# A change to a kernel

A Trainium2 kernel in raw Bass. Each change is traced through the code before it is run; then its result is given, and at the end why.

## The inputs

The reference program's inputs, by name, type and shape:

~~~text
x: float32 [16, 128, 256]
ctx_1024: float32 [16, 128, 256]
L0_xattn_Wq: float32 [256, 256]
L0_xattn_bq: float32 [256]
L0_xattn_Wk: float32 [256, 256]
L0_xattn_bk: float32 [256]
L0_xattn_Wv: float32 [256, 256]
L0_xattn_bv: float32 [256]
L0_xattn_Wo: float32 [256, 256]
L0_xattn_bo: float32 [256]
L0_ffn_wr: float32 [256, 8]
L0_ffn_br: float32 [8]
L0_ffn_w1: float32 [8, 256, 1024]
L0_ffn_b1: float32 [8, 1024]
L0_ffn_w2: float32 [8, 1024, 256]
L0_ffn_b2: float32 [8, 256]
~~~

## The kernel

This version passes the check below. Parts that the changes do not touch are left out, as marked.

~~~python
from contextlib import ExitStack
import concourse.bass as bass
from concourse import mybir
ALU = mybir.AluOpType
ACT = mybir.ActivationFunctionType
AX_X = mybir.AxisListType.X
F32 = mybir.dt.float32
F16 = mybir.dt.float16
BF16 = mybir.dt.bfloat16
I32 = mybir.dt.int32
def cross_attention_moe_kernel(nc, x, ctxT, wqT, bqT, wkT, bkT, wvT, bv, woT, bo, wr, br, w1, b1T, w2, b2, out):
    NB, S, D = x.shape
    P = 128
    KC = D // P
    HEADS = 16
    HD = D // HEADS
    HG = P // HD
    E, _, F = w1.shape
    FC = F // P
    NTOK = NB * S
    TILES = NTOK // P
    SLOTS = (NTOK + E * (P - 1)) // P
    SLOTS_W = SLOTS + SLOTS % 2
    EPS = 1e-5
    SCALE = float(HD) ** -0.5
    OUT_OF_BOUNDS = 2 * NTOK
    Y_RING = 3
    STRIP = 32
    STRIPS = P // STRIP
    PAIR = STRIP // HD
    RECORDS = 3
    AHEAD = 6
    FIRST = 10
# ... lines 34 to 40 stand in the diff
        def sb(name, shape, dt=F32):
            return ctx.enter_context(nc.sbuf_tensor(name, shape, dt))
# ... lines 43 to 47 left out
        gathered = sb("gathered", [P, SLOTS, 2 * D])
        xeT = sb("xeT", [P, 2, KC, P])
# ... lines 50 to 58 left out
        warm = sb("warm", [P, 1])
# ... lines 60 to 65 left out
        before = sb("before", [P, P], F16)
# ... lines 67 to 73 left out
        minus_half = sb("minus_half", [P, 1])
        tok_i = sb("tok_i", [P, NB], I32)
        tok1 = sb("tok1", [P, NB])
# ... lines 77 to 86 left out
        ones_pair = sb("ones_pair", [P, PAIR, STRIP])
# ... lines 88 to 94 left out
        probsT = sb("probsT", [P, STRIPS, KC * PAIR, P])
# ... lines 96 to 104 left out
        logits = sb("logits", [P, NB, E])
        best = sb("best", [P, NB])
# ... lines 107 to 112 stand in the diff
        place_hot = inputs[:, 2 * NB * D:2 * NB * D + NB * P // 2].bitcast(F16).rearrange("p (b k) -> p b k", k=P)
        hit = sb("hit", [P, NB, LATE])
        chosen = sb("chosen", [P, NB, LATE], F16)
        one_col = sb("one_col", [P, 1])
        PAD = E
        n_i = sb("n_i", [P, E], I32)
        n_sh = sb("n_sh", [P, E], I32)
        tiles = sb("tiles", [P, E])
        used = sb("used", [P, E + 1])
        used_16 = sb("used_16", [P, E])
        gap = sb("gap", [P, E])
        ends = sb("ends", [P, 4, PAD + E])
        slot_i = sb("slot_i", [P, SLOTS_W], I32)
        slot_f = sb("slot_f", [P, SLOTS_W])
        passed, passed_gap = (sb(n, [P, LATE, E]) for n in ("passed", "passed_gap"))
        slot_e = sb("slot_e", [P, SLOTS_W])
        slot_sum = sb("slot_sum", [P, SLOTS_W])
        slot_e_i = sb("slot_e_i", [P, SLOTS_W], I32)
        late_f = sb("late_f", [P, LATE])
        late_used = sb("late_used", [P, LATE])
        slot_code = sb("slot_code", [P, SLOTS_W])
        ids = sb("ids", [P, SLOTS_W])
        ids_pad = sb("ids_pad", [P, SLOTS_W])
        gather_i = sb("gather_i", [P, SLOTS_W], I32)
        scatter_i = sb("scatter_i", [P, SLOTS_W], I32)
        banks = [psum(f"bank{i}", [P, 512]) for i in range(8)]
        S_BANK, U_BANK, K_BANK, M_BANK, V_BANK = banks[0:4], banks[4], banks[5], banks[6], banks[7]
        H_BANK, Y_BANK = (banks[0:2], banks[4:6]), banks[2:4]
        records = nc.dram_tensor("records", [NTOK, 2 * D], F32).ap()
        names = """consts_pool masks_done wq_in wk_in wv_in wo_in wr_in bias_in w2_in b2_in bv_in bk_in bq_in
            bv_rep_done bv_ready bo_done ln1_stats ln1_aggr ln1_root xn_done xb_done xT_ready xT_taken q_ready q_taken qa_done
# ... lines 144 to 150 stand in the diff
        GROUPS = ((0, 1), (1, 2), (2, 4), (4, 8), (8, 12), (12, 16))
        group_of = [next(i for i, (lo, hi) in enumerate(GROUPS) if lo <= b < hi) for b in range(NB)]
        x_in = [sem(f"x_in{i}") for i in range(len(GROUPS))]
        ctx_in = [sem(f"ctx_in{i}") for i in range(len(GROUPS))]
        record_out = [sem(f"record_out{i}") for i in range(RECORDS)]
# ... lines 156 to 162 stand in the diff
            if n > 0:
                eng.wait_ge(sm[name], min(n, NB))
        block = ctx.enter_context(nc.Block())
        @block.sync
        def _(sp):
            def load_x(i):
                lo, hi = GROUPS[i]
                sp.dma_start(x_all[:, lo:hi], x[lo:hi].rearrange("b p d -> p b d")).then_inc(x_in[i], 16)
            def load_ctx(i):
                lo, hi = GROUPS[i]
                sp.dma_start(ctx_all[:, lo:hi].rearrange("p b c s -> p (b c) s"),
                             ctxT[lo:hi].rearrange("b (c p) s -> p (b c) s", p=P)).then_inc(ctx_in[i], 16)
# ... lines 175 to 192 left out
            for i in range(3, len(GROUPS)):
                load_x(i)
# ... lines 195 to 201 stand in the diff
            with nc.sync.register("slot_expert_sp") as reg:
                def load_up_weights(s):
                    sp.reg_load(reg, slot_e_i[0:1, s:s + 1])
# ... lines 205 to 207 left out
                    sp.dma_start(w1_slot[:, s % 2], w1[bass.ds(e, 1)].rearrange("o (c p) f -> p (o c) f", p=P))\
                        .then_inc(w1_in[s % 2], 16)
# ... lines 210 to 216 stand in the diff
                for s in range(EARLY, SLOTS):
                    load_up_weights(s)
        @block.gpsimd
        def _(pool):
            g = nc.gpsimd
            g.memset(ident[:], 0.0)
            g.memset(minus_half[:], -0.5)
            g.iota(iota_part_i[:], pattern=[[1, 1]], base=0, channel_multiplier=1).then_inc(sm["consts_pool"], 1)
            pool.wait_ge(sm["consts_pool"], 1)
            g.affine_select(out=ident[:], in_=ident[:], compare_op=ALU.not_equal, fill=1.0, base=0,
                            pattern=[[-1, P]], channel_multiplier=1).then_inc(sm["consts_pool"], 1)
            def attention_constants():
# ... lines 229 to 236 left out
                g.memset(ends[:], 0.0).then_inc(sm["consts_pool"], 1)
            def routing_constants():
# ... lines 239 to 246 left out
                g.iota(slot_i[:], pattern=[[1, SLOTS_W]], base=0, channel_multiplier=0).then_inc(sm["consts_pool"], 1)
# ... lines 248 to 252 left out
                g.tensor_copy(slot_f[:], slot_i[:]).then_inc(sm["consts_pool"], 1)
            def inverse_root(b, mean_var, spread, minus, root, step, aggr, steps, last):
                pool.wait_ge(sm[aggr], b + 1)
                if b >= 2:
                    pool.wait_ge(sm[last], b - 1)
                i = b % 2
                g.tensor_scalar(minus[:, i:i + 1], mean_var[:, i, 0:1], -1.0, 0.0, ALU.mult, ALU.add)
                g.tensor_scalar(spread[:, i:i + 1], mean_var[:, i, 1:2], EPS, 1.0, ALU.add, ALU.mult).then_inc(sm[steps], 1)
                pool.wait_ge(sm[steps], 6 * b + 1)
                g.tensor_tensor(root[:, i:i + 1], spread[:, i:i + 1], minus_half[:], ALU.pow).then_inc(sm[steps], 1)
                pool.wait_ge(sm[steps], 6 * b + 2)
                g.tensor_tensor(step[:, 0:1], root[:, i:i + 1], root[:, i:i + 1], ALU.mult).then_inc(sm[steps], 1)
                pool.wait_ge(sm[steps], 6 * b + 3)
                g.tensor_tensor(step[:, 1:2], step[:, 0:1], spread[:, i:i + 1], ALU.mult).then_inc(sm[steps], 1)
                pool.wait_ge(sm[steps], 6 * b + 4)
                g.tensor_scalar(step[:, 2:3], step[:, 1:2], -0.5, 1.5, ALU.mult, ALU.add).then_inc(sm[steps], 1)
                pool.wait_ge(sm[steps], 6 * b + 5)
                g.tensor_tensor(root[:, i:i + 1], root[:, i:i + 1], step[:, 2:3], ALU.mult).then_inc(sm[steps], 1)
                pool.wait_ge(sm[steps], 6 * b + 6)
            def normalize_x(b):
                inverse_root(b, mean_var1, spread1, minus1, root1, step1, "ln1_aggr", "ln1_root", "xn_done")
                wait_for(pool, "xT_ready", b - 1)
                g.tensor_scalar(xn[:, b % 2], x_all[:, b], minus1[:, b % 2:b % 2 + 1], root1[:, b % 2:b % 2 + 1],
                                ALU.add, ALU.mult).then_inc(sm["xn_done"], 1)
            def normalize_x1(b):
                inverse_root(b, mean_var2, spread2, minus2, root2, step2, "ln2_aggr", "ln2_root", "xn2_done")
                r = record[:, b % RECORDS]
                g.tensor_scalar(r[:, D:2 * D], r[:, 0:D], minus2[:, b % 2:b % 2 + 1], root2[:, b % 2:b % 2 + 1],
                                ALU.add, ALU.mult).then_inc(sm["xn2_done"], 1)
            def own_queries(b):
                pool.wait_ge(sm["q_taken"], b + 1)
                wait_for(pool, "st_ready", b - 1)
                for i in range(PAIR):
                    ins = g.tensor_scalar(q_pair[:, b % 2, i].rearrange("p c s -> p (c s)"),
                                          q_whole[:, b % 2].rearrange("p c s -> p (c s)"), own_top[:, i:i + 1], 0.0,
                                          ALU.mult, ALU.add)
                ins.then_inc(sm["qa_done"], 1)
            def add_bo(b):
# ... lines 291 to 293 left out
                g.tensor_tensor(x_all[:, b], x_all[:, b], bo_all[:], ALU.add).then_inc(sm["xb_done"], 1)
# ... lines 295 to 297 left out
            normalize_x(1)
            pool.wait_ge(sm["masks_done"], 5)
# ... lines 300 to 305 stand in the diff
                for b in range(mid, hi):
# ... lines 307 to 313 stand in the diff
                    .then_inc(y_out[s % Y_RING], 16)
            def gather(s):
                rows = records[0:FIRST * P, :] if s < EARLY else records[:, :]
                g.indirect_dma_start(out=gathered[:, s], out_offset=None, in_=rows,
                                     in_offset=bass.IndirectOffsetOnAxis(ap=gather_i[:, s:s + 1], axis=0))\
                    .then_inc(gathered_in[s], 16)
            def wait_records(n):
                for i in range(RECORDS):
                    pool.wait_ge(record_out[i], 16 * ((n - 1 - i) // RECORDS + 1))
# ... lines 323 to 345 stand in the diff
            for s in range(SLOTS):
                scatter(s)
                if s + EARLY + AHEAD < SLOTS:
                    gather(s + EARLY + AHEAD)
            for i in range(Y_RING):
                pool.wait_ge(y_out[i], 16 * ((SLOTS - 1 - i) // Y_RING + 1))
        @block.scalar
        def _(act):
            a = nc.scalar
            def rep(v, n):
                return v.rearrange("(o n) -> o n", o=1).broadcast_to([P, n])
# ... lines 357 to 359 left out
            act.dma_start(br_sb[:], rep(br, E)).then_inc(sm["bias_in"], 16)
            act.dma_start(b1_sb[:], b1T).then_inc(sm["bias_in"], 16)
# ... lines 362 to 368 stand in the diff
                wait_for(act, "st_ready", b - 1)
                for c in range(KC):
                    for i in range(PAIR):
                        ins = a.activation(k_pair[:, b % 2, c, i], K_BANK[:, P * c:P * (c + 1)], ACT.Identity,
                                           scale=own[:, i:i + 1], bias=bk_pair[:, i, c:c + 1])
                ins.then_inc(sm["k_taken"], 1)
            def take_v(b):
                act.wait_ge(sm["v_ready"], b + 1)
                wait_for(act, "av_ready", b - 1)
                strips = v_pair[:, b % 2].rearrange("p c j m d -> p (c j) m d")
                for i in range(PAIR):
                    ins = a.copy(strips[:, :, PAIR - i], V_BANK[:, 0:D].rearrange("p (r e d) -> p r e d", e=PAIR, d=HD)[:, :, i])
                ins.then_inc(sm["v_taken"], 1)
            def take_xT(b):
                act.wait_ge(sm["xT_ready"], b + 1)
                wait_for(act, "q_ready", b)
                a.copy(xnT[:], M_BANK[:, D:2 * D].rearrange("p (c s) -> p c s", c=KC)).then_inc(sm["xT_taken"], 1)
            def exps(b):
                act.wait_ge(sm["st_ready"], b + 1)
                wait_for(act, "av_ready", b)
                for j in range(STRIPS):
                    ins = a.activation(probsT[:, j].rearrange("p h k -> p (h k)"), S_BANK[j][:], ACT.Exp, scale=SCALE)
                ins.then_inc(sm["exp_done"], 1)
            def take_x2T(b):
                act.wait_ge(sm["x2T_ready"], b + 1)
                wait_for(act, "xT_ready", b + 6)
                wait_for(act, "logits_ready", b)
                a.copy(x2T[:], M_BANK[:, 0:D].rearrange("p (c s) -> p c s", c=KC)).then_inc(sm["x2T_taken"], 1)
            def take_q(b):
# ... lines 398 to 402 left out
                ins.then_inc(sm["q_taken"], 1)
# ... lines 404 to 415 left out
            def gelu(s, half, reg):
# ... lines 417 to 419 left out
                act.wait_ge(sm["hT_ready"], s * 2 + half + 1)
                for c in range(half * 4, half * 4 + 4):
# ... lines 422 to 431 stand in the diff
                exps(b)
                if b == 0:
                    take_v(1)
                    take_xT(2)
                elif live(b + 2):
                    take_q(b + 2)
                if live(b - 2):
# ... lines 439 to 459 stand in the diff
                gelu(2, 1, reg)
                act.wait_ge(sm["slots_done"], 2)
                for s in range(EARLY, SLOTS):
                    a.reg_load(reg, slot_e_i[0:1, s:s + 1])
# ... lines 464 to 466 left out
        def _(dve):
            v = nc.vector
            def masks():
                dve.wait_ge(sm["consts_pool"], 1)
                v.tensor_scalar(strip_i[:], iota_part_i[:], STRIP - 1, None, ALU.bitwise_and).then_inc(sm["masks_done"], 1)
# ... lines 472 to 481 left out
                v.tensor_tensor(own_top[:], own[:], top[:], ALU.add).then_inc(sm["masks_done"], 1)
# ... lines 483 to 486 left out
            def spread_bv():
                dve.wait_ge(sm["bv_in"], 16)
                v.tensor_copy(bv_rep[:], bv_col[:].unsqueeze(2).broadcast_to([P, KC, P])).then_inc(sm["bv_rep_done"], 1)
# ... lines 490 to 496 left out
            def stats_x1(b):
                dve.wait_ge(sm["x1_done"], b + 1)
# ... lines 499 to 510 left out
            def shift_queries(b):
                dve.wait_ge(sm["nm_ready"], b + 1)
                dve.wait_ge(sm["qa_done"], b + 1)
                for i in range(PAIR):
                    mine = q_pair[:, b % 2, i].rearrange("p c s -> p (c s)")
                    ins = v.scalar_tensor_tensor(out=mine, in0=M_BANK[:, 0:D], scalar=top[:, i:i + 1], in1=mine,
                                                 op0=ALU.mult, op1=ALU.add)
                ins.then_inc(sm["q2_done"], 1)
            def weigh(b):
                dve.wait_ge(sm["av_ready"], b + 1)
                v.reciprocal(recips[:], U_BANK[:, D:2 * D]).then_inc(sm["recip_done"], 1)
# ... lines 522 to 525 left out
            def residual(b):
# ... lines 527 to 530 left out
                v.tensor_tensor(record[:, b % RECORDS, 0:D], U_BANK[:, 0:D], x_all[:, b], ALU.add).then_inc(sm["x1_done"], 1)
# ... lines 532 to 538 left out
            def link(ins):
                n[0] += 1
                ins.then_inc(sm["table"], 1)
                dve.wait_ge(sm["table"], n[0])
            def choose(stage):
                lo, hi, _ = STAGES[stage]
# ... lines 545 to 547 left out
                dve.wait_ge(sm["logits_taken"], hi)
                link(v.tensor_tensor(logits[:, lo:hi], logits[:, lo:hi], br_sb[:].unsqueeze(1).broadcast_to(by_expert), ALU.add))
                link(v.tensor_reduce(best[:, lo:hi], logits[:, lo:hi], AX_X, ALU.max))
                link(v.tensor_tensor(keyed[:, lo:hi], logits[:, lo:hi], best[:, lo:hi].unsqueeze(2).broadcast_to(by_expert),
                                     ALU.is_equal))
                link(v.tensor_tensor(keyed[:, lo:hi], keyed[:, lo:hi], rev[:].unsqueeze(1).broadcast_to(by_expert), ALU.mult))
                link(v.tensor_reduce(key[:, lo:hi], keyed[:, lo:hi], AX_X, ALU.max))
                v.tensor_tensor(onehot[:, lo:hi], keyed[:, lo:hi], key[:, lo:hi].unsqueeze(2).broadcast_to(by_expert),
                                ALU.is_equal).then_inc(sm["onehot_done"], 1)
                dve.wait_ge(sm["onehot_done"], stage + 1)
                link(v.tensor_scalar(e_code[:, lo:hi], key[:, lo:hi], -float(TILES), float(E * TILES), ALU.mult, ALU.add))
# ... lines 559 to 566 stand in the diff
                link(v.tensor_reduce(rank[:, lo:hi], ranked[:, lo:hi], AX_X, ALU.add))
                link(v.tensor_copy(rank_i[:, lo:hi], rank[:, lo:hi]))
# ... lines 569 to 575 stand in the diff
                by_place = [P, mid - lo, P]
                v.tensor_tensor(place_hot[:, lo:mid], iota_row[:].unsqueeze(1).broadcast_to(by_place),
                                place[:, lo:mid].unsqueeze(2).broadcast_to(by_place), ALU.is_equal)\
                    .then_inc(sm["place_hot_dve"], 1)
# ... lines 580 to 595 stand in the diff
                                     ends[:, 3, PAD:].unsqueeze(1).broadcast_to(by_slot), ALU.is_ge))
                v.tensor_reduce(slot_e[:, first:last], past, AX_X, ALU.add)
                link(v.tensor_tensor(past_gap, past, gap[:].unsqueeze(1).broadcast_to(by_slot), ALU.mult))
                link(v.tensor_reduce(slot_sum[:, first:last], past_gap, AX_X, ALU.add))
                v.tensor_scalar(slot_e_i[:, first:last], slot_e[:, first:last], float(E - 1), None, ALU.min)\
# ... lines 601 to 606 stand in the diff
                link(v.tensor_scalar(used_16[:], used[:, 1:E + 1], float(TILES), None, ALU.add))
                link(v.tensor_scalar(late_f[:], slot_f[:, EARLY:SLOTS], -float(EARLY), None, ALU.add))
                link(v.tensor_scalar(late_used[:], late_f[:], used[:, 0:1], None, ALU.add))
            def choose_tokens(stage):
# ... lines 611 to 666 stand in the diff
                    v.tensor_copy(xeT[:, s % 2], V_BANK[:, 0:D].rearrange("p (c s) -> p c s", c=KC))\
                        .then_inc(sm["xeT_taken"], 1)
                def add_b2(s):
                    v.reg_load(reg, slot_e_i[0:1, s:s + 1])
                    e = nc.s_assert_within(v.snap(reg), 0, E - 1)
                    dve.wait_ge(gathered_in[s], 16)
                    v.tensor_tensor(gathered[:, s, 0:D], gathered[:, s, 0:D], b2_sb[:, bass.ds(e * D, D)], ALU.add)\
                        .then_inc(sm["b2_done"], 1)
                def finish(s):
# ... lines 676 to 678 left out
                        dve.wait_ge(y_out[s % Y_RING], s // Y_RING * 16)
                    v.tensor_tensor(y_sb[:, s % Y_RING], gathered[:, s, 0:D], Y_BANK[s % 2][:, 0:D], ALU.add)\
# ... lines 681 to 699 stand in the diff
                take_xe(3)
                add_b2(3)
                finish(2)
                take_xe(4)
                for s in range(EARLY, SLOTS):
                    if s + 2 < SLOTS:
                        take_xe(s + 2)
                    if s + 1 < SLOTS:
# ... lines 708 to 710 left out
        def _(pe):
            t = nc.tensor
            def scores(b):
                pe.wait_ge(sm["q_taken"], b + 1)
                pe.wait_ge(sm["k_taken"], b + 1)
                wait_for(pe, "exp_done", b)
                for c in range(KC):
                    for j in range(STRIPS):
                        rows = slice(STRIP * j, STRIP * (j + 1))
# ... lines 720 to 725 stand in the diff
                wait_for(pe, "x1_done", b)
# ... lines 727 to 729 left out
                for c in range(KC):
                    for i in range(PAIR):
                        for j in range(STRIPS):
# ... lines 733 to 750 stand in the diff
            def project_k(b):
                if b == 0:
# ... lines 753 to 759 stand in the diff
                                       start=(c == 0), stop=(c == KC - 1))
                ins.then_inc(sm["k_ready"], 1)
            def turn_peaks(b):
# ... lines 763 to 765 left out
                for c in range(KC):
                    ins = t.transpose(M_BANK[:, P * c:P * (c + 1)], peaks[:, c], ident[:])
                ins.then_inc(sm["nm_ready"], 1)
            def project_v(b):
                if b == 0:
                    pe.wait_ge(sm["wv_in"], 16)
                wait_for(pe, "q_taken", b + 1)
# ... lines 773 to 793 left out
            def turn_x1(b):
                pe.wait_ge(sm["xn2_done"], b + 1)
                wait_for(pe, "q2_done", b + 3)
                wait_for(pe, "xT_taken", b + 5)
                wait_for(pe, "x2T_taken", b)
                for c in range(KC):
                    ins = t.transpose(M_BANK[:, P * c:P * (c + 1)], record[:, b % RECORDS, D + P * c:D + P * (c + 1)], ident[:])
                ins.then_inc(sm["x2T_ready"], 1)
            def project_q(b):
# ... lines 803 to 805 left out
                wait_for(pe, "v_taken", b)
                wait_for(pe, "q_taken", b)
# ... lines 808 to 812 left out
            def project_o(b):
                pe.wait_ge(sm["o_done"], b + 1)
                for c in range(KC):
                    ins = t.matmul(U_BANK[:, 0:D], oT[:, c], wo_sb[:, c], start=(c == 0), stop=(c == KC - 1))
                ins.then_inc(sm["y_ready"], 1)
# ... lines 818 to 829 left out
            def count_ranks(stage, bank):
                lo, hi, _ = STAGES[stage]
                m = hi - lo
                pe.wait_ge(sm["onehot_done"], stage + 1)
                t.matmul(bank[:, 0:(m + 1) * E], before[:], onehot[:, lo:hi + 1].rearrange("p b e -> p (b e)"), start=True, stop=False)
                for b in range(hi):
                    later = max(b + 1 - lo, 0)
                    ins = t.matmul(bank[:, later * E:(m + 1) * E], ones[:],
                                   onehot[:, b:b + 1].broadcast_to([P, m + 1 - later, E]), start=False, stop=(b == hi - 1))
                ins.then_inc(sm["rank_ready"], 1)
# ... lines 840 to 846 stand in the diff
                for b in range(hi):
                    ins = t.matmul(bank[:, 0:last - first], place_hot[:, b], chosen[:, b, 0:last - first],
                                   start=(b == 0), stop=(b == hi - 1))
# ... lines 850 to 855 stand in the diff
                if b == 1:
                    project_q(2)
                if live(b - 1):
# ... lines 859 to 886 stand in the diff
                    turn_x(2)
                    project_bv()
                elif live(b + 3):
# ... lines 890 to 903 stand in the diff
                for c in range(KC):
                    ins = t.transpose(V_BANK[:, P * c:P * (c + 1)], gathered[:, s, D + P * c:D + P * (c + 1)], ident[:])
                ins.then_inc(sm["xeT_ready"], 1)
            def up(s, halves=(0, 1)):
                if halves[0] == 0:
                    pe.wait_ge(w1_in[s % 2], (s // 2 + 1) * 16)
# ... lines 910 to 917 stand in the diff
                for f in range(halves[0] * 4, halves[-1] * 4 + 4):
                    for c in range(KC):
                        ins = t.matmul(H_BANK[s % 2][f // 4][:, P * (f % 4):P * (f % 4 + 1)],
                                       w1_slot[:, s % 2, c, P * f:P * (f + 1)], xeT[:, s % 2, c],
                                       start=(c == 0), stop=(c == KC - 1))
                    if f % 4 == 3:
                        ins.then_inc(sm["hT_ready"], 1)
            def down(s, reg, halves=(0, 1)):
                if halves[0] == 0:
                    t.reg_load(reg, slot_e_i[0:1, s:s + 1])
# ... lines 928 to 939 left out
            with nc.tensor.register("slot_expert_0") as reg0, nc.tensor.register("slot_expert_1") as reg1:
                pe.wait_ge(sm["w2_in"], 16 * E)
# ... lines 942 to 958 stand in the diff
                down(2, reg0)
                turn_xe(3)
                up(3)
                turn_xe(4)
                for s in range(EARLY, SLOTS):
                    if s + 1 < SLOTS:
                        up(s + 1)
                    if s + 2 < SLOTS:
                        turn_xe(s + 2)
                    down(s, (reg0, reg1)[s % 2])
def kernel(x, ctx_1024, L0_xattn_Wq, L0_xattn_bq, L0_xattn_Wk, L0_xattn_bk, L0_xattn_Wv, L0_xattn_bv, L0_xattn_Wo,
# ... lines 970 to 974 left out
    E, F = np.asarray(L0_ffn_b1).shape
# ... lines 976 to 993 left out
~~~

## The check

Each version is built for the chip and then run in the instruction-level simulator with its race detector on. The run must end, and the outputs must be finite and agree with the reference within bounds. A version can fail by a data race, a semaphore race, a deadlock, NaN or inf, wrong values, a read of memory that it has not written, or a refusal by the build. The simulator fills memory that was never written with NaN and refuses most reads of bytes that still belong to an earlier tile. The race detector takes semaphore waits and drains, with what follows from them, as order. Queue order serves between TensorE's matmuls and transposes, except in the row-tile case below; on another engine it does not order a compute instruction's write after an earlier compute instruction's read, whatever the distance. It also counts as data races, when nothing orders them, two engines on one PSUM bank and 32-partition quadrant, reads included; two matmuls from different row tiles of one tiling mode into one bank and quadrant; and two Pool instructions in which different Q7 cores both read or both write the same 16 partitions, the cores being counted from each operand's start partition. A wait on an engine's compute instruction covers its earlier compute instructions. Most reads of SBUF or PSUM bytes last written under another tensor's name are refused, padding included.

## Change 1, to the kernel above

~~~diff
--- before.py
+++ after.py
@@ -34,7 +34,6 @@
     EARLY = 3
     LATE = SLOTS - EARLY
     WARM = 20
-    LAST = NB + 4
     assert FIRST * P - E * (P - 1) > (EARLY - 1) * P
     assert S == P and D == KC * P and E * TILES == P
     with ExitStack() as ctx:
@@ -107,6 +106,8 @@
         keyed = sb("keyed", [P, NB, E])
         key = sb("key", [P, NB])
         onehot = sb("onehot", [P, NB + 1, E], F16)
+        early_ranks = sb("early_ranks", [P, (FIRST + 1) * E])
+        fold_4, fold_2 = sb("fold_4", [P, EARLY, E // 2]), sb("fold_2", [P, EARLY, E // 4])
         ranked = sb("ranked", [P, NB, E])
         rank, place, e_code, code = (sb(n, [P, NB]) for n in ("rank", "place", "e_code", "code"))
         rank_i, tile_i, place_i = (sb(n, [P, NB], I32) for n in ("rank_i", "tile_i", "place_i"))
@@ -144,7 +145,7 @@
             k_ready k_taken v_ready v_taken s_ready max_done nm_ready q2_done st_ready exp_done av_ready recip_done o_done
             y_ready x1_done ln2_stats ln2_aggr ln2_root xn2_done x2T_ready x2T_taken logits_ready logits_taken
             onehot_done rank_ready rank_taken places_done place_hot_dve place_hot_pool chosen_done table
-            ids_ready ids_taken index_done slots_done
+            table_pool rank_saved tiles_done codes_done ids_ready ids_taken gather_ready scatter_ready slots_done
             xeT_ready xeT_taken hT_ready gelu_done ye_ready ye_done
             b2_done""".split()
         sm = {n: sem(n) for n in names}
@@ -156,7 +157,8 @@
         w1_in = [sem("w1_in0"), sem("w1_in1")]
         gathered_in = [sem(f"gathered_in{i}") for i in range(SLOTS)]
         y_out = [sem(f"y_out{i}") for i in range(Y_RING)]
-        STAGES = ((0, FIRST, 6), (FIRST, NB, 13))
+        STAGES = ((0, FIRST, FIRST), (FIRST, NB, 13))
+        RANKS, IDS = (K_BANK[:, D + P:], M_BANK), (V_BANK, M_BANK)
         def live(b):
             return 0 <= b < NB
         def wait_for(eng, name, n):
@@ -195,7 +197,7 @@
                 load_ctx(i)
             sp.dma_start(b2_sb[:], b2.rearrange("(o n) -> o n", o=1).broadcast_to([P, E * D])).then_inc(sm["b2_in"], 16)
             load_down_weights(0)
-            for b in range(FIRST + 3):
+            for b in range(FIRST + 2):
                 save_record(b)
                 if b + 1 < E:
                     load_down_weights(b + 1)
@@ -210,7 +212,7 @@
                 sp.wait_ge(sm["slots_done"], 1)
                 load_up_weights(0)
                 load_up_weights(1)
-                for b in range(FIRST + 3, NB):
+                for b in range(FIRST + 2, NB):
                     save_record(b)
                 load_up_weights(2)
                 sp.wait_ge(sm["slots_done"], 2)
@@ -300,6 +302,42 @@
             own_queries(0)
             normalize_x(2)
             routing_constants()
+            n_pool = [0]
+            def link(ins):
+                n_pool[0] += 1
+                ins.then_inc(sm["table_pool"], 1)
+                pool.wait_ge(sm["table_pool"], n_pool[0])
+            def fold(out, in_):
+                link(g.tensor_tensor(fold_4[:], in_[:, :, 0:4], in_[:, :, 4:8], ALU.add))
+                link(g.tensor_tensor(fold_2[:], fold_4[:, :, 0:2], fold_4[:, :, 2:4], ALU.add))
+                link(g.tensor_tensor(out, fold_2[:, :, 0], fold_2[:, :, 1], ALU.add))
+            def name_early_slots():
+                by_slot = [P, EARLY, E]
+                index = slot_f[:, 0:EARLY]
+                past, past_gap = passed[:, 0:EARLY], passed_gap[:, 0:EARLY]
+                pool.wait_ge(sm["tiles_done"], 1)
+                g.tensor_scalar(gap[:], tiles[:], -1.0, float(TILES), ALU.mult, ALU.add)
+                link(g.tensor_tensor(ends[:, 0, PAD:], tiles[:], used[:, 0:E], ALU.subtract))
+                for k, shift in enumerate((1, 2, 4)):
+                    link(g.tensor_tensor(ends[:, k + 1, PAD:], ends[:, k, PAD:], ends[:, k, PAD - shift:PAD + E - shift], ALU.add))
+                for s in range(EARLY):
+                    ins = g.tensor_scalar(past[:, s], ends[:, 3, PAD:], float(s), 1.0, ALU.is_le, ALU.mult)
+                link(ins)
+                fold(slot_e[:, 0:EARLY], past)
+                g.tensor_scalar(slot_e_i[:, 0:EARLY], slot_e[:, 0:EARLY], float(E - 1), 0.0, ALU.min, ALU.add)\
+                    .then_inc(sm["slots_done"], 1)
+                link(g.tensor_tensor(past_gap, past, gap[:].unsqueeze(1).broadcast_to(by_slot), ALU.mult))
+                fold(slot_sum[:, 0:EARLY], past_gap)
+                link(g.tensor_tensor(slot_code[:, 0:EARLY], slot_sum[:, 0:EARLY], index, ALU.add))
+            def choose_early_tokens():
+                by_slot = [P, FIRST, EARLY]
+                pool.wait_ge(sm["codes_done"], 1)
+                for s in range(EARLY):
+                    ins = g.tensor_scalar(hit[:, 0:FIRST, s], code[:, 0:FIRST], slot_code[:, s:s + 1], one_col[:],
+                                          ALU.is_equal, ALU.mult)
+                link(ins)
+                g.tensor_tensor(chosen[:, 0:FIRST, 0:EARLY], hit[:, 0:FIRST, 0:EARLY],
+                                tok1[:, 0:FIRST].unsqueeze(2).broadcast_to(by_slot), ALU.mult).then_inc(sm["chosen_done"], 1)
             def place_rows(stage):
                 lo, hi, mid = STAGES[stage]
                 pool.wait_ge(sm["places_done"], stage + 1)
@@ -307,7 +345,7 @@
                     g.tensor_scalar(place_hot[:, b], iota_row[:], place[:, b:b + 1], one_col[:], ALU.is_equal, ALU.mult)\
                         .then_inc(sm["place_hot_pool"], 1)
             def scatter(s):
-                pool.wait_ge(sm["index_done"], 2 if s < EARLY else 4)
+                pool.wait_ge(sm["scatter_ready"], 1 if s < EARLY else 2)
                 pool.wait_ge(sm["ye_done"], s + 1)
                 g.indirect_dma_start(out=out[:, :], out_offset=bass.IndirectOffsetOnAxis(ap=scatter_i[:, s:s + 1], axis=0),
                                      in_=y_sb[:, s % Y_RING], in_offset=None, bounds_check=NTOK - 1, oob_is_err=False)\
@@ -323,23 +361,25 @@
             for b in range(NB):
                 if live(b + 3):
                     normalize_x(b + 3)
+                if b == FIRST + 4:
+                    name_early_slots()
+                    choose_early_tokens()
+                if b == FIRST + 5:
+                    pool.wait_ge(sm["ids_taken"], 1)
+                    link(g.tensor_scalar(gather_i[:, 0:EARLY], ids[:, 0:EARLY], -1.0, 0.0, ALU.add, ALU.max))
+                    wait_records(FIRST)
+                    pool.wait_ge(sm["x1_done"], 2 * EARLY)
+                    for s in range(EARLY):
+                        gather(s)
                 if live(b - 2):
                     normalize_x1(b - 2)
                 if live(b + 1):
                     own_queries(b + 1)
                 add_bo(b)
-                if b == NB - 2:
-                    place_rows(0)
-            pool.wait_ge(sm["index_done"], 1)
-            wait_records(FIRST)
-            pool.wait_ge(sm["x1_done"], 2 * EARLY)
-            gather(0)
-            gather(1)
             normalize_x1(NB - 2)
-            gather(2)
             normalize_x1(NB - 1)
             place_rows(1)
-            pool.wait_ge(sm["index_done"], 3)
+            pool.wait_ge(sm["gather_ready"], 1)
             wait_records(NB)
             for s in range(EARLY, EARLY + AHEAD):
                 gather(s)
@@ -362,7 +402,7 @@
             act.dma_start(bv_col[:], bv.rearrange("(c p) -> p c", p=P), allow_slow_non_contiguous=True).then_inc(sm["bv_in"], 16)
             def take_logits(b):
                 act.wait_ge(sm["logits_ready"], b + 1)
-                bank = K_BANK[:, 0:E] if b < NB - 1 else M_BANK[:, D:D + E]
+                bank = (K_BANK if b < NB - 1 else M_BANK)[:, D:D + E]
                 a.copy(logits[:, b], bank).then_inc(sm["logits_taken"], 1)
             def take_k(b):
                 act.wait_ge(sm["k_ready"], b + 1)
@@ -422,10 +462,21 @@
                     ins = a.activation(hT[:, s % 2, c], H_BANK[s % 2][c // 4][:, P * (c % 4):P * (c % 4 + 1)], ACT.Gelu,
                                        bias=b1_sb[:, bass.ds(e * FC + c, 1)])
                 ins.then_inc(sm["gelu_done"], 1)
+            def take_xe(s):
+                act.wait_ge(sm["xeT_ready"], s + 1)
+                a.copy(xeT[:, s % 2], V_BANK[:, 0:D].rearrange("p (c s) -> p c s", c=KC)).then_inc(sm["xeT_taken"], 1)
             for b in range(NB):
                 if b == 1:
                     take_q(2)
                     take_xT(3)
+                if live(b - 3):
+                    take_logits(b - 3)
+                if b == FIRST + 3:
+                    act.wait_ge(sm["rank_ready"], 1)
+                    a.copy(early_ranks[:], RANKS[0][:, 0:(FIRST + 1) * E]).then_inc(sm["rank_saved"], 1)
+                if b == FIRST + 5:
+                    act.wait_ge(sm["ids_ready"], 1)
+                    a.copy(ids[:, 0:EARLY], IDS[0][:, 0:EARLY]).then_inc(sm["ids_taken"], 1)
                 if live(b + 1) and b > 0:
                     take_k(b + 1)
                     take_v(b + 1)
@@ -439,21 +490,22 @@
                     take_x2T(b - 2)
                 if live(b + 3) and b > 0:
                     take_xT(b + 3)
-                if live(b - 3):
-                    take_logits(b - 3)
+            a.activation(warm[:], minus_half[:], ACT.Gelu)
             take_logits(NB - 3)
+            take_xe(0)
+            take_xe(1)
             take_x2T(NB - 2)
-            take_logits(NB - 2)
             act.wait_ge(sm["bias_in"], 16 * 3)
             with nc.scalar.register("slot_expert_act") as reg:
                 act.wait_ge(sm["slots_done"], 1)
                 a.reg_load(reg, slot_e_i[0:1, 0:1])
                 gelu(0, 0, reg)
+                take_logits(NB - 2)
+                take_x2T(NB - 1)
                 gelu(0, 1, reg)
-                take_x2T(NB - 1)
+                take_logits(NB - 1)
                 a.reg_load(reg, slot_e_i[0:1, 1:2])
                 gelu(1, 0, reg)
-                take_logits(NB - 1)
                 gelu(1, 1, reg)
                 a.reg_load(reg, slot_e_i[0:1, 2:3])
                 gelu(2, 0, reg)
@@ -559,8 +611,14 @@
             def find_places(stage, bank):
                 lo, hi, mid = STAGES[stage]
                 m = hi - lo
-                dve.wait_ge(sm["rank_ready"], stage + 1)
+                if stage == 0:
+                    dve.wait_ge(sm["rank_saved"], 1)
+                else:
+                    dve.wait_ge(sm["rank_ready"], stage + 1)
                 link(v.tensor_scalar(n_i[:], bank[:, m * E:(m + 1) * E], float((P - 1) * stage), None, ALU.add))
+                if stage == 0:
+                    link(v.tensor_scalar(n_sh[:], n_i[:], 7, None, ALU.logical_shift_right))
+                    v.tensor_copy(tiles[:], n_sh[:]).then_inc(sm["tiles_done"], 1)
                 v.tensor_tensor(ranked[:, lo:hi], bank[:, 0:m * E].rearrange("p (b e) -> p b e", e=E), onehot[:, lo:hi],
                                 ALU.mult).then_inc(sm["rank_taken"], 1)
                 dve.wait_ge(sm["rank_taken"], stage + 1)
@@ -569,7 +627,7 @@
                 link(v.tensor_scalar(place_i[:, lo:hi], rank_i[:, lo:hi], P - 1, None, ALU.bitwise_and))
                 v.tensor_copy(place[:, lo:hi], place_i[:, lo:hi]).then_inc(sm["places_done"], 1)
                 link(v.tensor_scalar(tile_i[:, lo:hi], rank_i[:, lo:hi], 7, None, ALU.logical_shift_right))
-                link(v.tensor_tensor(code[:, lo:hi], tile_i[:, lo:hi], e_code[:, lo:hi], ALU.add))
+                v.tensor_tensor(code[:, lo:hi], tile_i[:, lo:hi], e_code[:, lo:hi], ALU.add).then_inc(sm["codes_done"], 1)
             def place_rows(stage):
                 lo, hi, mid = STAGES[stage]
                 dve.wait_ge(sm["places_done"], stage + 1)
@@ -580,16 +638,13 @@
             def count_tiles(stage):
                 link(v.tensor_scalar(n_sh[:], n_i[:], 7, None, ALU.logical_shift_right))
                 link(v.tensor_copy(tiles[:], n_sh[:]))
-                if stage == 0:
-                    v.tensor_scalar(gap[:], tiles[:], -1.0, float(TILES), ALU.mult, ALU.add)
-                else:
-                    v.tensor_tensor(gap[:], used_16[:], tiles[:], ALU.subtract)
+                v.tensor_tensor(gap[:], used_16[:], tiles[:], ALU.subtract)
                 link(v.tensor_tensor(ends[:, 0, PAD:], tiles[:], used[:, 0:E], ALU.subtract))
                 for k, shift in enumerate((1, 2, 4)):
                     link(v.tensor_tensor(ends[:, k + 1, PAD:], ends[:, k, PAD:], ends[:, k, PAD - shift:PAD + E - shift], ALU.add))
             def name_slots(stage):
                 first, last = ((0, EARLY), (EARLY, SLOTS))[stage]
-                index, base = ((slot_f[:, 0:EARLY], slot_f[:, 0:EARLY]), (late_f[:], late_used[:]))[stage]
+                index, base = late_f[:], late_used[:]
                 by_slot = [P, last - first, E]
                 past, past_gap = passed[:, 0:last - first], passed_gap[:, 0:last - first]
                 link(v.tensor_tensor(past, index.unsqueeze(2).broadcast_to(by_slot),
@@ -601,6 +656,7 @@
                     .then_inc(sm["slots_done"], 1)
                 link(v.tensor_tensor(slot_code[:, first:last], slot_sum[:, first:last], base, ALU.add))
             def keep_used():
+                dve.wait_ge(sm["chosen_done"], 1)
                 link(v.tensor_tensor(used[:, 0:E], ends[:, 3, PAD:], tiles[:], ALU.subtract))
                 link(v.tensor_scalar(used[:, 0:E], used[:, 0:E], -1.0, float(EARLY), ALU.mult, ALU.add))
                 link(v.scalar_tensor_tensor(out=used[:, 0:E], in0=used[:, 0:E], scalar=0.0, in1=tiles[:], op0=ALU.max, op1=ALU.min))
@@ -611,56 +667,51 @@
                 _, hi, _ = STAGES[stage]
                 first, last = ((0, EARLY), (EARLY, SLOTS))[stage]
                 by_slot = [P, hi, last - first]
-                if stage > 0:
-                    dve.wait_ge(sm["ids_ready"], stage)
+                dve.wait_ge(sm["ids_ready"], stage)
+                dve.wait_ge(sm["codes_done"], stage + 1)
                 link(v.tensor_tensor(hit[:, 0:hi, 0:last - first], code[:, 0:hi].unsqueeze(2).broadcast_to(by_slot),
                                      slot_code[:, first:last].unsqueeze(1).broadcast_to(by_slot), ALU.is_equal))
                 v.tensor_tensor(chosen[:, 0:hi, 0:last - first], hit[:, 0:hi, 0:last - first],
                                 tok1[:, 0:hi].unsqueeze(2).broadcast_to(by_slot), ALU.mult).then_inc(sm["chosen_done"], 1)
-            def take_ids(stage, bank):
+            def take_ids(bank):
+                dve.wait_ge(sm["ids_ready"], 2)
+                v.tensor_copy(ids[:, EARLY:SLOTS], bank[:, 0:LATE]).then_inc(sm["ids_taken"], 1)
+                dve.wait_ge(sm["ids_taken"], 2)
+                v.tensor_scalar(gather_i[:, EARLY:SLOTS], ids[:, EARLY:SLOTS], -1.0, 0.0, ALU.add, ALU.max)\
+                    .then_inc(sm["gather_ready"], 1)
+            def spread_ids(stage):
                 first, last = ((0, EARLY), (EARLY, SLOTS))[stage]
-                dve.wait_ge(sm["ids_ready"], stage + 1)
-                v.tensor_copy(ids[:, first:last], bank[:, 0:last - first]).then_inc(sm["ids_taken"], 1)
                 dve.wait_ge(sm["ids_taken"], stage + 1)
-                v.tensor_scalar(gather_i[:, first:last], ids[:, first:last], -1.0, 0.0, ALU.add, ALU.max)\
-                    .then_inc(sm["index_done"], 1)
                 link(v.tensor_scalar(ids_pad[:, first:last], ids[:, first:last], 0.0, float(OUT_OF_BOUNDS), ALU.is_equal, ALU.mult))
                 v.scalar_tensor_tensor(out=scatter_i[:, first:last], in0=ids[:, first:last], scalar=-1.0,
-                                       in1=ids_pad[:, first:last], op0=ALU.add, op1=ALU.add).then_inc(sm["index_done"], 1)
+                                       in1=ids_pad[:, first:last], op0=ALU.add, op1=ALU.add).then_inc(sm["scatter_ready"], 1)
             for b in range(NB):
                 maxima(b)
                 if b == 0:
                     stats_x(3)
-                if b == NB - 2:
-                    find_places(0, V_BANK)
-                if b == NB - 1:
-                    place_rows(0)
                 shift_queries(b)
                 if b == 0:
                     dve.wait_ge(sm["bv_ready"], 1)
                     dve.wait_ge(sm["bias_in"], 16 * 3)
                     v.tensor_tensor(bo_all[:], U_BANK[:, 0:D], bo_sb[:], ALU.add).then_inc(sm["bo_done"], 1)
-                if b == NB - 1:
-                    choose_tokens(0)
                 if live(b - 1):
                     weigh(b - 1)
                 if live(b + 4):
                     stats_x(b + 4)
-                if b == NB - 3:
+                if b == FIRST + 2:
                     choose(0)
-                if b == NB - 2:
-                    count_tiles(0)
-                if b == NB - 1:
-                    take_ids(0, V_BANK)
+                if b == FIRST + 3:
+                    find_places(0, early_ranks)
+                if b == FIRST + 4:
+                    place_rows(0)
                 if live(b - 1):
                     residual(b - 1)
                     stats_x1(b - 1)
-                if b == NB - 2:
-                    name_slots(0)
+            keep_used()
+            spread_ids(0)
             weigh(NB - 1)
             residual(NB - 1)
             stats_x1(NB - 1)
-            keep_used()
             with nc.vector.register("slot_expert_dve") as reg:
                 def take_xe(s):
                     dve.wait_ge(sm["xeT_ready"], s + 1)
@@ -681,19 +732,18 @@
                         .then_inc(sm["ye_done"], 1)
                 dve.wait_ge(sm["b2_in"], 16)
                 dve.wait_ge(sm["slots_done"], 1)
-                take_xe(0)
-                take_xe(1)
                 add_b2(0)
                 add_b2(1)
                 take_xe(2)
                 choose(1)
-                find_places(1, M_BANK)
+                find_places(1, RANKS[1])
                 place_rows(1)
                 count_tiles(1)
                 name_slots(1)
                 choose_tokens(1)
+                take_ids(IDS[1])
                 finish(0)
-                take_ids(1, M_BANK)
+                spread_ids(1)
                 add_b2(2)
                 finish(1)
                 dve.wait_ge(sm["slots_done"], 2)
@@ -720,6 +770,12 @@
                         ins = t.matmul(S_BANK[j][:, PAIR * P * c:PAIR * P * (c + 1)], q_whole[rows, b % 2, c],
                                        k_pair[rows, b % 2, c].rearrange("p i k -> p (i k)"), start=True, stop=True)
                 ins.then_inc(sm["s_ready"], 1)
+            def sum_probs():
+                for i in range(PAIR):
+                    for j in range(STRIPS):
+                        ins = t.matmul(U_BANK[STRIP * j:STRIP * (j + 1), D:2 * D], ones_pair[:, i],
+                                       probsT[:, j, i::PAIR], start=(i == 0), stop=(i == PAIR - 1))
+                return ins
             def weigh_values(b):
                 pe.wait_ge(sm["exp_done"], b + 1)
                 pe.wait_ge(sm["v_taken"], b + 1)
@@ -733,18 +789,14 @@
                             two = v_pair[:, b % 2, c, j, PAIR * i:PAIR * (i + 1)].rearrange("p m d -> p (m d)")
                             t.matmul(U_BANK[STRIP * j:STRIP * (j + 1), P * c:P * (c + 1)], two, probsT[:, j, PAIR * c + i],
                                      start=(i == 0), stop=(i == PAIR - 1))
-                for i in range(PAIR):
-                    for j in range(STRIPS):
-                        ins = t.matmul(U_BANK[STRIP * j:STRIP * (j + 1), D:2 * D], ones_pair[:, i],
-                                       probsT[:, j, i::PAIR], start=(i == 0), stop=(i == PAIR - 1))
-                ins.then_inc(sm["av_ready"], 1)
+                sum_probs().then_inc(sm["av_ready"], 1)
             def route(b):
                 pe.wait_ge(sm["x2T_taken"], b + 1)
-                wait_for(pe, "k_taken", b + 5)
+                wait_for(pe, "k_taken", b + 4)
                 wait_for(pe, "logits_taken", b)
                 if b == 0:
                     pe.wait_ge(sm["wr_in"], 16)
-                bank = K_BANK[:, 0:E] if b < NB - 1 else M_BANK[:, D:D + E]
+                bank = (K_BANK if b < NB - 1 else M_BANK)[:, D:D + E]
                 for c in range(KC):
                     ins = t.matmul(bank, x2T[:, c], wr_sb[:, c], start=(c == 0), stop=(c == KC - 1))
                 ins.then_inc(sm["logits_ready"], 1)
@@ -753,7 +805,9 @@
                     pe.wait_ge(sm["wk_in"], 16)
                 pe.wait_ge(ctx_in[group_of[b]], 16)
                 wait_for(pe, "k_taken", b)
-                wait_for(pe, "logits_taken", b - 4)
+                wait_for(pe, "logits_taken", b - 3)
+                if b == FIRST + 4:
+                    pe.wait_ge(sm["rank_saved"], 1)
                 for m in range(KC):
                     for c in range(KC):
                         ins = t.matmul(K_BANK[:, P * m:P * (m + 1)], wk_sb[:, c, P * m:P * (m + 1)], ctx_all[:, b, c],
@@ -840,7 +894,10 @@
             def name_tokens(stage, bank):
                 lo, hi, mid = STAGES[stage]
                 first, last = ((0, EARLY), (EARLY, SLOTS))[stage]
-                pe.wait_ge(sm["rank_taken"], stage + 1)
+                if stage == 0:
+                    pe.wait_ge(sm["v_taken"], NB)
+                else:
+                    pe.wait_ge(sm["rank_taken"], 2)
                 pe.wait_ge(sm["place_hot_dve"], stage + 1)
                 pe.wait_ge(sm["place_hot_pool"], sum(h - m for _, h, m in STAGES[:stage + 1]))
                 pe.wait_ge(sm["chosen_done"], stage + 1)
@@ -850,6 +907,12 @@
                 ins.then_inc(sm["ids_ready"], 1)
             for b in range(NB):
                 scores(b)
+                if live(b - 3):
+                    route(b - 3)
+                if b == FIRST + 3:
+                    count_ranks(0, RANKS[0])
+                if b == FIRST + 5:
+                    name_tokens(0, IDS[0])
                 if b == 0:
                     project_v(0)
                     turn_x(1)
@@ -859,28 +922,18 @@
                     weigh_values(b - 1)
                 if b == 1:
                     turn_x(3)
-                if b == NB - 2:
-                    pe.wait_ge(sm["q_taken"], NB)
-                    count_ranks(0, V_BANK)
                 if live(b + 1):
                     project_k(b + 1)
                 turn_peaks(b)
                 if b == 0:
                     project_q(1)
                 elif live(b + 1):
-                    if b == NB - 2:
-                        pe.wait_ge(sm["rank_taken"], 1)
                     project_v(b + 1)
                 shifted_scores(b)
-                if b == NB - 1:
-                    pe.wait_ge(sm["v_taken"], NB)
-                    name_tokens(0, V_BANK)
                 if b == 0:
                     project_v(1)
                 if live(b + 2) and b > 0:
                     project_q(b + 2)
-                if live(b - 3):
-                    route(b - 3)
                 if live(b - 2):
                     turn_x1(b - 2)
                 if b == 0:
@@ -890,14 +943,12 @@
                     turn_x(b + 3)
                 if live(b - 1):
                     project_o(b - 1)
+            route(NB - 3)
             weigh_values(NB - 1)
-            route(NB - 3)
-            turn_x1(NB - 2)
-            project_o(NB - 1)
-            route(NB - 2)
             def turn_xe(s):
                 pe.wait_ge(gathered_in[s], 16)
                 if s == 0:
+                    pe.wait_ge(sm["v_taken"], NB)
                     pe.wait_ge(sm["ids_taken"], 1)
                 if s > 0:
                     pe.wait_ge(sm["xeT_taken"], s)
@@ -910,8 +961,6 @@
                     pe.wait_ge(sm["xeT_taken"], s + 1)
                     if s >= 2:
                         pe.wait_ge(sm["gelu_done"], (s - 1) * 2)
-                    if s == 0:
-                        pe.wait_ge(sm["exp_done"], NB)
                     if s == 1:
                         pe.wait_ge(sm["x1_done"], NB)
                         pe.wait_ge(sm["logits_taken"], NB - 1)
@@ -942,17 +991,22 @@
                 pe.wait_ge(sm["slots_done"], 1)
                 turn_xe(0)
                 turn_xe(1)
-                up(0)
+                up(0, (0,))
+                turn_x1(NB - 2)
+                project_o(NB - 1)
+                up(0, (1,))
+                route(NB - 2)
                 turn_x1(NB - 1)
-                up(1)
+                up(1, (0,))
+                route(NB - 1)
+                up(1, (1,))
                 turn_xe(2)
-                route(NB - 1)
                 down(0, reg0, (0,))
                 pe.wait_ge(sm["logits_taken"], NB)
-                count_ranks(1, M_BANK)
+                count_ranks(1, RANKS[1])
                 down(0, reg0, (1,))
                 up(2, (0,))
-                name_tokens(1, M_BANK)
+                name_tokens(1, IDS[1])
                 up(2, (1,))
                 down(1, reg1)
                 pe.wait_ge(sm["slots_done"], 2)
~~~

### Trace

1. Hunks in order.
- Names: `LAST` goes. `early_ranks`, `fold_4`, `fold_2` are new SBUF. Semaphores `index_done` out; `table_pool`, `rank_saved`, `tiles_done`, `codes_done`, `gather_ready`, `scatter_ready` in. `RANKS = (K_BANK[:, D + P:], M_BANK)`, `IDS = (V_BANK, M_BANK)`.
- SP: 12 records are saved before the `slots_done` wait, formerly 13.
- Pool: takes over naming of the early slots, early `chosen`, `gather_i[:, 0:EARLY]` and early gathers at b = 14 and 15.
- ACT: logits move to K_BANK columns D:D+E and earlier in the trip; copies of ranks and early ids are added, with `take_xe(0)`, `take_xe(1)`.
- DVE: `choose(0)` at b = 12, `find_places(0)` at 13, `place_rows(0)` at 14; `take_ids` is split.
- PE: `route(b-3)` moves right after `scores(b)`; `count_ranks(0)` at b = 13 into K_BANK; `name_tokens(0)` at b = 15 into V_BANK; the tail is interleaved with `up`.

2. Sizes. GROUPS end at 16, so NB = 16. Each of the four S_BANKs holds KC blocks of PAIR*P columns, PAIR*P*KC = 512; `M_BANK[:, D:2 * D]` fits 512 columns; x is [16, 128, 256], so D = 256 and KC = 2. HEADS = 16 gives HD = 16, PAIR = 2. The folds over 0:4 and 4:8 give E = 8, so TILES = 16. NTOK = 2048, SLOTS = 3064 // 128 = 23, LATE = 20. Ranks need (10+1)*8 = 88 columns from 384, ending at 472, inside the bank. `early_ranks` is 352 bytes per partition; growth is small.

3. Does K_BANK, now with three users, keep PE and ACT apart? Columns: k at 0:256, logits at 256:264, ranks at 384:472. All cover 128 partitions, so every pair shares bank and quadrants; disjoint columns do not help. The Trainium skill's PSUM page says two engines on one bank and quadrant collide, whatever the address.
First routed trip, b = 3: `scores(3)` waits `k_taken` 4; `route(0)` waits `k_taken` 4 and nothing for logits. `project_k(4)` then waits `logits_taken` 4 - 3 = 1, which covers the read of logits 0. Middle trip, b = 8: `route(5)` waits `k_taken` 9 and `logits_taken` 5; `project_k(9)` waits `logits_taken` 6. Ordinary trips are guarded in both directions.

4. Trip b = 13 on PE. `scores(13)` waits `k_taken` 14. `route(10)` waits `x2T_taken` 11, `k_taken` 14, `logits_taken` 10, writes K_BANK[:, 256:264] and raises `logits_ready` to 11. Next comes `count_ranks(0, RANKS[0])`, whose only wait is `pe.wait_ge(sm["onehot_done"], stage + 1)`, that is 1. It then writes K_BANK[:, 384:472] with `start=True`, followed by ten accumulating matmuls.
ACT on the same trip: `take_logits(10)` waits `logits_ready` 11 and runs `a.copy(logits[:, b], bank)`, reading K_BANK[:, 256:264]. Only then does it wait for `rank_ready`.
Does `onehot_done` 1 imply that this copy ended?

5. The producer is `choose(0)` on DVE at b = 12. It waits `dve.wait_ge(sm["logits_taken"], hi)` with hi = 10, meaning logits 0 to 9. The copy in question is the eleventh, and cannot start before `route(10)` on PE, at b = 13. Three lines of `choose` are left out; the printed wait asks for 10, and nothing printed on DVE ahead of `onehot_done` asks for 11. On PE no line stands between `route(10)` and the rank matmuls except the `onehot_done` wait, and the body of `count_ranks` is printed whole. The wait that would cover it, `logits_taken` 11, sits in `project_k(14)`, which runs after `count_ranks`. So PE writes K_BANK while ACT's read of K_BANK has no order with it: a bank conflict under the detector. Queue order on PE says nothing about ACT.

6. Could `rank_ready` order them in the other direction? ACT's copy of ranks waits for it, yet `take_logits(10)` stands before that wait. Neither access precedes the other by any semaphore, so the finding holds on every schedule as a missing order.

7. V_BANK at b = 15: `name_tokens(0)` waits `v_taken` 16, and `take_v(15)` is on ACT's b = 14. ACT then reads ids after `ids_ready` 1, and `turn_xe(0)` waits `ids_taken` 1. That bank is guarded.

8. Could the new loop deadlock first? ACT's b = 13 waits `rank_ready`, needing `onehot_done`, needing `logits_taken` 10 from ACT's b = 12 and `route(9)` on PE's b = 12. Then `rank_saved` feeds DVE at 13, `tiles_done` and `codes_done` feed Pool at 14, DVE's `place_rows(0)` at 14 and Pool's `chosen_done` feed PE at 15. Each dependency goes forward. SP saves records 0 to 11; `residual(14)` needs the ring slot of record 11, already issued, and `slots_done` 1 comes at Pool's b = 14.

9. Pool handoffs. `ends`, `gap`, `passed` written by Pool are later rewritten by DVE after `keep_used` waits `chosen_done` 1, and the Pool chain is linked ahead of that. `choose_tokens(1)` waits `ids_ready` 1 before replacing `chosen`, and `codes_done` 2 before reading `code`. `early_ranks` is fully written by ACT before `rank_saved`. The Pool operands are all SBUF, so the no-PSUM rule holds.

10. Tail. `up(0)` loses its `exp_done` 16 wait, but it waits `xeT_taken` 1, and ACT's `take_xe(0)` follows `exps(15)`, so the wait covers it. `up(1, (0,))` takes banks 4 and 5 after `x1_done` 16 and `logits_taken` 15; ACT reaches `take_logits(14)` after `gelu(0, 0)`, fed by `up(0, (0,))`. `count_ranks(1)` follows an explicit `logits_taken` 16 wait, exactly the sort of cover that the stage 0 call lacks.

11. Weighing. No build refusal, deadlock or unwritten read was found in the printed lines. The one fault is the unordered pair in K_BANK at b = 13: PE's rank matmuls against ACT's copy of logits 10. The forecast is that the race detector will report a PSUM bank conflict there.

Verdict before the run: it fails with a data race (chance of passing: 8 in 100).

### Result

The version failed with a data race.

~~~text
PsumBankConflict: PSUM bank conflict (core 0): Activation READ(bank5) and the earlier PE WRITE(bank5) both use PSUM bank 5, partitions 0-31, and nothing orders them: the earlier instruction is PE instruction #911 and engine Activation is only synchronized with PE instructions through #900.
Prior Instruction I-6160 :  PE Matmult out=[dt.float32@bank5_set+464:[[512, 128], [1, 8]]] in=[dt.float16@onehot_set+72:[[136, 128], [1, 8]], dt.float16@ones_set:[[128, 128], [1, 128]]] start_tensor_calc=False stop_tensor_calc=True tile_size=(128, 128) tile_position=(0, 0)  update:S[rank_ready]++1
Current Instruction I-1776 : ACT TensorCopy wait:S[logits_ready]>=11 out=[dt.float32@logits_set+80:[[128, 128], [1, 8]]] in=[dt.float32@bank5_set+256:[[512, 128], [1, 8]]]  update:S[logits_taken]++1
~~~

## Trying a fix

Steps 4 and 5 found this: bank5 is K_BANK, the ACT read with `logits_ready` >= 11 is `take_logits(10)`, and the PE write is the tenth accumulating matmul of `count_ranks(0, RANKS[0])`. PE must wait for `logits_taken` 11 first; the stage 1 call already has such a wait.

~~~diff
--- before.py
+++ after.py
@@ -911,4 +911,5 @@
                     route(b - 3)
                 if b == FIRST + 3:
+                    pe.wait_ge(sm["logits_taken"], FIRST + 1)
                     count_ranks(0, RANKS[0])
                 if b == FIRST + 5:
~~~

`route(10)` raises `logits_ready` to 11 ahead of the new wait, and ACT copies those logits before it waits for `rank_ready`, so the wait is met without a cycle. `project_k(14)` already waits for `rank_saved`, which guards the other side. The remaining risk is a second fault in left-out lines, such as what shares the bytes of `place_hot`, now written a trip earlier. Chance of passing: 83 in 100.

The patched version passed the check.

The run confirms that the wait for `logits_taken` 11 closes the conflict and that no cycle follows; the patched version was not run on a chip. It is a cure: it gives up only the overlap of that copy with PE's rank matmuls and with `weigh_values(12)` queued behind them; `project_k(14)` waits for the same count anyway. The wait could also stand inside `count_ranks` for stage 0. "now written a trip earlier" holds for blocks 0 to 5; Pool wrote blocks 6 to 9 at b = 14 before.

## Why change 1 failed

The deciding rule, in the check and the Trainium skill's PSUM page, forbids two engines on one bank and quadrant at once, whatever the columns. In the original kernel the early ranks went to `V_BANK` and these logits to `K_BANK`, so the pair never met. On a chip an overlap raises `PSUM_COLLISION` and can corrupt the read, by that page; not run there.

The trace in hindsight. Steps 4 and 5 decided it, and the run of the change bears them out.

Step 10 is false in "`up(1, (0,))` takes banks 4 and 5": with f from 0 to 3, `H_BANK[1][f // 4]` is bank 4 only, and bank 5 is written by `up(1, (1,))`. The conclusion there stands, since the `logits_taken` 15 wait precedes both halves. Step 1 is wrong that Pool takes over the early gathers: Pool issued them before the change too, after its loop.

Step 5 left three lines of `choose` open; the message shows that they supply no order. The passing run of the patched version closes steps 7 to 9 for the simulator, and no second fault showed.

To carry over. When a matmul group is moved into a PSUM bank and quadrant that another engine still reads or writes, count which of those accesses its wait really covers, in issue order, even if the columns are disjoint.
